# A change to a kernel

A Trainium2 kernel in raw Bass. Each change is traced through the code before it is run; then its result is given, and at the end why.

## The inputs

The reference program's inputs, by name, type and shape:

~~~text
L0_attn_x: float32 [2, 4096, 512]
L0_attn_time_maa_x: float32 [512]
L0_attn_time_maa: float32 [4, 1, 1, 512]
L0_attn_maa_w1: float32 [128, 512]
L0_attn_maa_w2: float32 [4, 32, 512]
L0_attn_decay_w1: float32 [64, 512]
L0_attn_decay_w2: float32 [64, 512]
L0_attn_aaa_w1: float32 [16, 512]
L0_attn_aaa_w2: float32 [16, 512]
L0_attn_kkk_w1: float32 [16, 512]
L0_attn_kkk_w2: float32 [16, 512]
L0_attn_gate_w1: float32 [128, 512]
L0_attn_gate_w2: float32 [128, 512]
L0_attn_ma_w1: float32 [16, 512]
L0_attn_ma_w2: float32 [16, 512]
L0_attn_mk_w1: float32 [16, 512]
L0_attn_mk_w2: float32 [16, 512]
L0_attn_time_decay: float32 [512]
L0_attn_time_faaaa: float32 [512]
L0_attn_time_aaaaa: float32 [512]
L0_attn_time_misc_a: float32 [512]
L0_attn_time_misc_k: float32 [512]
L0_attn_Wr: float32 [512, 512]
L0_attn_Wk: float32 [512, 512]
L0_attn_Wv: float32 [512, 512]
L0_attn_Wo: float32 [512, 512]
L0_attn_ln_w: float32 [512]
L0_attn_ln_b: float32 [512]
L0_ffn_weight_q: int8 [512, 512]
L0_ffn_weight_scale: float32 [512]
L0_ffn_bias: float32 [512]
~~~

## The kernel

This version passes the check below. Parts that the changes do not touch are left out, as marked.

~~~python
from contextlib import ExitStack
import concourse.bass as bass
from concourse import mybir
F32 = mybir.dt.float32
BF16 = mybir.dt.bfloat16
I32 = mybir.dt.int32
ALU = mybir.AluOpType
ACT = mybir.ActivationFunctionType
AX = mybir.AxisListType
P = 128
HS = 32
CHUNK = 32
HALF = CHUNK // 2
TB = 64
DECAY_SCALE = -0.6065306597126334
LN_EPS = 1e-5
GN_EPS = 64e-5
KK_FLOOR = 1e-24
SIG_FLOOR = 2.0 ** -60
SS_SCALE = 2.0 ** 20
LN_SS_SCALE = 20 * 0.6931471805599453
Q_EPS = 1e-6
ROUND = 1.5 * 2.0 ** 23
ONE_WA, ONE_MA, ONE_MK = 80, 112, 48
def count(i, per_tile, k):
    return i * per_tile + k
def rwkv_ffn_kernel(nc, a, out):
    B, T, C = a["x"].shape
    KB = C // P
    QH = P // HS
    NC = TB // CHUNK
    G = KB * B * NC
    GS = KB * B
    TOK = B * TB
    W = KB * TOK
    NT = T // TB
    assert TOK == P and W == 512 and C % P == 0
    with ExitStack() as ctx:
        def sb(name, shape, dt=F32):
            return ctx.enter_context(nc.sbuf_tensor(name, shape, dt))
        def sem(name):
            return ctx.enter_context(nc.semaphore(name))
# ... lines 43 to 53 left out
        AAA, MA, KKK, MK = range(4)
# ... lines 55 to 64 left out
        mask_half = sb("mask_half", [P, CHUNK])
# ... lines 66 to 81 left out
        XWA, XK, XV, XRG = range(4)
# ... lines 83 to 102 left out
        def in_spare(groups):
            lo_, hi_ = spare_used[0], spare_used[0] + groups * HS
            assert hi_ <= KB * C * 2
            spare_used[0] = hi_
            return spare[:, lo_:hi_].rearrange("p (g t) -> p g t", t=HS)
        plast = sb("plast", [P, G, 2])
        vT2 = sb("vT2", [P, G, 2, HS])
        vT = sb("vT", [P, G, HS])
        vT_raw = in_spare(G)
        v_sum = sb("v_sum", [P, G])
        qk = in_spare(G)
        qkT = sb("qkT", [P, G, HS])
        rk = sb("rk", [P, G])
        km = sb("km", [P, G, 3, CHUNK])
        first = sb("first", [P, G, 4, CHUNK])
        pw = sb("pw", [P, G, 2, CHUNK])
        pt = in_spare(G)
        te = in_spare(G)
        bt2, kt2 = (in_spare(2 * G).rearrange("p (g h) t -> p g h t", h=2) for _ in range(2))
        tx = sb("tx", [P, G, CHUNK])
        rhs_sb = sb("rhs_sb", [P, GS, HS])
        u2 = sb("u2", [P, GS, 2, HS])
        state = [sb(f"state{n}", [P, GS, HS]) for n in range(2)]
        s_old2 = sb("s_old2", [P, GS, 2, HS])
        gate = sb("gate", [P, W])
        rkv = sb("rkv", [P, W])
        xres = sb("xres", [P, C])
        y_sb, yc, ysq = sb("y_sb", [P, W]), sb("yc", [P, W]), sb("ysq", [P, W])
        gn_var = sb("gn_var", [P, G])
        gn_rstd = sb("gn_rstd", [P, W])
        bn2, mv2, rs2 = sb("bn2", [P, 6]), sb("mv2", [P, 2]), sb("rs2", [P, 2])
        x2n = sb("x2n", [P, C])
        qs = sb("qs", [P, 3])
        q_bf = sb("q_bf", [P, C], BF16)
        qT = sb("qT", [P, KB, TOK], BF16)
        x2b = sb("x2b", [P, C])
        o_sb = sb("o_sb", [P, C])
        fb = [ctx.enter_context(nc.psum_tensor(f"bank{n}", [P, 512], F32)) for n in range(4)]
        bank_a, bank_b = (ctx.enter_context(nc.psum_tensor(f"bank_{n}", [P, 1024], F32)) for n in "ab")
        MIX_BANK = (1, 3, 2, 0)
        (x_loaded, res_loaded, stored, mix_loaded, project_loaded, loaded, zeroed, pool_const, const_done, masks_done,
         ffn_done) = (
            sem(n) for n in ("x_loaded", "res_loaded", "stored", "mix_loaded", "project_loaded", "loaded", "zeroed",
                             "pool_const", "const_done", "masks_done", "ffn_done"))
        (p_xT, p_lo, p_xm, p_hid, p_hg, p_z, p_gates, p_k, p_v, p_r) = (
            sem(f"p_{n}") for n in "xT lo xm hid hg z gates k v r".split())
        (v_st1, v_shift1, v_xx, v_mix, v_xm, v_w, v_cum, v_kk, v_sqT, v_kss, v_ss, v_rn, v_kkn, v_a, v_b,
         v_wm, v_k, v_q) = (
            sem(f"v_{n}") for n in
            "st1 shift1 xx mix xm w cum kk sqT kss ss rn kkn a b wm k q".split())
        (a_xn, a_carry, a_xT, a_lo, a_hid, a_hg, a_z, a_sig, a_a, a_ma, a_mk, a_k, a_sq, a_lnsig, a_p, a_pinv,
         a_lnss, a_rn, a_ew, a_v, a_r) = (
            sem(f"a_{n}") for n in
            "xn carry xT lo hid hg z sig a ma mk k sq lnsig p pinv lnss rn ew v r".split())
        g_rs1, g_xm, g_keep, g_kp, g_kz, g_kkp = (sem(f"g_{n}") for n in "rs1 xm keep kp kz kkp".split())
        (p_sb, p_sk, p_pw, p_t4, p_t, p_rhs, p_u, p_s, p_g) = (
            sem(f"p_{n}") for n in "sb sk pw t4 t rhs u s g".split())
        (v_pl, v_vraw, v_vsum, v_vT, v_qkT, v_rk, v_blT, v_klT, v_pm, v_km, v_e, v_ptT, v_sums, v_te, v_t4, v_tx,
         v_teT, v_t, v_rhs, v_state, v_rkv) = (
            sem(f"v_{n}") for n in
            "pl vraw vsum vT qkT rk blT klT pm km e ptT sums te t4 tx teT t rhs state rkv".split())
        a_pw, a_u, a_y, a_g, a_b2, a_k2, a_vT2 = (sem(f"a_{n}") for n in "pw u y g b2 k2 vT2".split())
        g_qk, g_qkf, g_rkv = (sem(f"g_{n}") for n in "qk qkf rkv".split())
        sold = sem("sold")
        p_o, p_qT, p_ffn = (sem(f"p_{n}") for n in "o qT ffn".split())
        (v_ysqT, v_yvar, v_yrs, v_z1, v_yg, v_x2, v_st2, v_x2n, v_qs, v_q1, v_q2, v_ffn) = (
            sem(f"v_{n}") for n in "ysqT yvar yrs z1 yg x2 st2 x2n qs q1 q2 ffn".split())
        a_ysq, a_lnv, a_rstd, a_affine, a_qT = (sem(f"a_{n}") for n in "ysq lnv rstd affine qT".split())
        g_z3, g_rs2, g_x2b, g_out = (sem(f"g_{n}") for n in "z3 rs2 x2b out".split())
        x_tiles = a["x"].rearrange("b (n t) c -> n b t c", t=TB)
        out_tiles = out.rearrange("b (n t) c -> n b t c", t=TB)
        def rows(name):
            return a[name].rearrange("(k p) n -> p k n", p=P)
        R1 = a["decay_w1"].shape[1]
        R2 = a["aaa_w1"].shape[1]
        RG = a["maa_w2"].shape[1]
        LIN = 64
        assert R1 <= LIN and R2 <= 16 and RG == HS
        mix_loads = [(maa_x[:], a["time_maa_x"]), (maa[:], a["time_maa"]), (w_maa1[:], rows("maa_w1"))] + [
            (w_maa2[RG * g:RG * (g + 1), :], a["maa_w2"][g]) for g in range(4)]
        mix_padded_loads = [
            (w_hwa[:, :, 0:R1], rows("decay_w1")),
            (w_hwa[:, :, LIN:LIN + R2], rows("aaa_w1")),
# ... lines 186 to 211 left out
        MIX_LOADED = 16 * (len(mix_loads) + len(mix_padded_loads))
        PROJECT_LOADED = 16 * len(project_loads)
        LOADED = 16 * len(other_loads)
        block = ctx.enter_context(nc.Block())
        def quad(h):
            return slice(HS * h, HS * h + HS)
        def two_heads(h):
            return slice(2 * HS * h, 2 * HS * h + 2 * HS)
        def pairs(bank):
            return bank[:].rearrange("p (g j t) -> p g j t", j=2, t=CHUNK)
        RHS, OUT, NEW, SOL = range(4)
        def step_bank(c):
            return (bank_b, bank_a)[c]
        def step_part(c, part):
            return step_bank(c)[:].rearrange("p (g j t) -> p g j t", j=4, t=CHUNK)[:, :, part, :]
        POWERS = 3
        @block.sync
        def _(sp):
            def load_x(i):
                sp.wait_ge(a_xn, count(i, 1, 0))
                for b in range(B):
                    sp.dma_start(xin[b * TB:(b + 1) * TB, :], x_tiles[i, b]).then_inc(x_loaded, 16)
            def load_residual(m):
                sp.wait_ge(stored, count(m, 32, 0))
                sp.wait_ge(g_x2b, count(m, 1, 0))
                sp.wait_ge(v_x2n, count(m, 1, 0))
                for b in range(B):
                    sp.dma_start(xres[b * TB:(b + 1) * TB, :], x_tiles[m, b]).then_inc(res_loaded, 16)
            def store(m):
                sp.wait_ge(g_out, count(m, 1, 1))
                for b in range(B):
                    sp.dma_start(out_tiles[m, b], o_sb[b * TB:(b + 1) * TB, :]).then_inc(stored, 16)
            for b in range(B):
                sp.dma_start(xin[b * TB:(b + 1) * TB, :], x_tiles[0, b]).then_inc(x_loaded, 16)
            for dst, src in mix_loads:
                sp.dma_start(dst, src).then_inc(mix_loaded, 16)
            sp.wait_ge(zeroed, 2)
            for dst, src in mix_padded_loads:
                sp.dma_start(dst, src).then_inc(mix_loaded, 16)
            sp.wait_ge(zeroed, 5)
            for dst, src in project_loads:
                sp.dma_start(dst, src).then_inc(project_loaded, 16)
            for dst, src in other_loads:
                sp.dma_start(dst, src).then_inc(loaded, 16)
            for b in range(B):
                sp.dma_start(xres[b * TB:(b + 1) * TB, :], x_tiles[0, b]).then_inc(res_loaded, 16)
            for j in range(1, 4):
                load_x(j)
# ... lines 260 to 263 left out
            for n in range(NT - 4, NT):
                store(n)
                if n < NT - 1:
                    load_residual(n + 1)
            sp.wait_ge(stored, 32 * NT)
        @block.gpsimd
        def _(pool):
            steps = [0]
            def then(ins):
                steps[0] += 1
                ins.then_inc(pool_const, 1)
                pool.wait_ge(pool_const, steps[0])
            def keep(t, base, per_row, per_col, compare=ALU.is_ge, fill=0.0):
                then(pool.affine_select(out=t, in_=t, compare_op=compare, fill=fill, base=base,
                                        pattern=[[per_col, t.shape[1]]], channel_multiplier=per_row))
            def constants():
# ... lines 280 to 301 left out
                then(pool.memset(chunk_reset[:].rearrange("p (g t) -> p g t", t=CHUNK)[:, :, 0:1], 0.0))
                pool.memset(state[0][:], 0.0).then_inc(v_state, 1)
                pool.memset(xT[:, :, :, 0:1], 0.0).then_inc(const_done, 1)
            def masks():
# ... lines 306 to 322 left out
                nc.gpsimd.tensor_tensor(first[:, :, 1, HALF:], ident_half[:].unsqueeze(1).to_broadcast([P, G, HALF]),
                                        ident_half[:].unsqueeze(1).to_broadcast([P, G, HALF]),
                                        ALU.mult).then_inc(pool_const, 1)
                nc.gpsimd.tensor_tensor(aq[:, :, 2, :], ident32[:].unsqueeze(1).to_broadcast([P, G, HS]),
                                        ident32[:].unsqueeze(1).to_broadcast([P, G, HS]),
                                        ALU.mult).then_inc(masks_done, 1)
            def by_chunk(t):
                return t[:].rearrange("p (g t) -> p g t", t=CHUNK)
            def mul(out_, in0, in1):
                return nc.gpsimd.tensor_tensor(out_, in0, in1, ALU.mult)
            def add(out_, in0, in1):
                return nc.gpsimd.tensor_tensor(out_, in0, in1, ALU.add)
            def norm_rstd(i):
                pool.wait_ge(v_st1, count(i, 3, 3))
                nc.gpsimd.tensor_tensor(rs1[:, 1:2], rs1[:, 0:1], minus_half[:], ALU.pow).then_inc(g_rs1, 1)
            def mixed_inputs(i, first, last):
                for n in range(first, last + 1):
                    pool.wait_ge(v_xm, count(i, 4, n + 1))
                    add(xm[n][:], xm[n][:], xT[:, :, :, 1:]).then_inc(g_xm, 1)
            def kept_keys(i):
                pool.wait_ge(v_k, count(i, 1, 0))
                pool.wait_ge(a_a, count(i, 1, 1))
                pool.wait_ge(a_ma, count(i, 1, 1))
                mul(kept[:], ga[:], gma[:]).then_inc(g_keep, 1)
            def undecayed(i):
                pool.wait_ge(a_pinv, count(i, 1, 1))
                mul(kmod[:], by_chunk(kraw), pinv[:, :, 1:]).then_inc(g_kp, 1)
                pool.wait_ge(v_kkn, count(i, 1, 1))
                mul(kkp[:], by_chunk(kk), pinv[:, :, 1:]).then_inc(g_kkp, 1)
                pool.wait_ge(g_kp, count(i, 1, 1))
                pool.wait_ge(a_ew, count(i, 1, 1))
                mul(kmod[:], kmod[:], by_chunk(z)).then_inc(g_kz, 1)
            def bonus(m):
                pool.wait_ge(v_q, count(m, 1, 1))
                mul(qk, aq[:, :, 1, :], kt[:]).then_inc(g_qk, 1)
            def weighted_bonus(m):
                pool.wait_ge(v_qkT, count(m, 1, 1))
                by_block = qkT[:].rearrange("p (k n) t -> p k n t", k=KB)
                mul(by_block, by_block, faaaa_T[:].unsqueeze(2).to_broadcast([P, KB, B * NC, HS])).then_inc(g_qkf, 1)
            def bonus_values(m):
                pool.wait_ge(v_rk, count(m, 1, 1))
                mul(qkT[:], vT_raw, rk[:].unsqueeze(2).to_broadcast([P, G, HS])).then_inc(g_rkv, 1)
            def decayed_state(m):
                pool.wait_ge(v_pl, count(m, 1, 1))
                pool.wait_ge(v_state, count(m, NC, 1))
                pl = plast[:].rearrange("p (g c) h -> p g c h", c=NC)[:, :, 0, :].unsqueeze(3).to_broadcast(
                    [P, GS, 2, HS])
                mul(s_old2[:], state[0][:].unsqueeze(2).to_broadcast([P, GS, 2, HS]), pl).then_inc(sold, 1)
            def add_bonus(n):
                pool.wait_ge(a_affine, count(n, 1, 1))
                add(yc[:], yc[:], rkv[:]).then_inc(g_z3, 1)
            def norm2_rstd(n):
                pool.wait_ge(v_st2, count(n, 3, 3))
                nc.gpsimd.tensor_tensor(rs2[:, 1:2], rs2[:, 0:1], minus_half[:], ALU.pow).then_inc(g_rs2, 1)
            def residual_bias(n):
                add(x2b[:], xres[:], ffn_bias[:]).then_inc(g_x2b, 1)
            def finish_rows(n):
                pool.wait_ge(g_x2b, count(n, 1, 1))
                pool.wait_ge(v_ffn, count(n, 1, 1))
                add(o_sb[:], o_sb[:], x2b[:]).then_inc(g_out, 1)
            def tile_step(i, mix=True, project=True, solve=True, finish=True):
                j, m, n = i + 1, i - 1, i - 2
                if mix:
                    norm_rstd(j)
                if project:
                    kept_keys(i)
                if solve:
                    decayed_state(m)
                    bonus(m)
                if finish:
                    add_bonus(n)
                if solve:
                    weighted_bonus(m)
                if project:
                    undecayed(i)
                if solve:
                    bonus_values(m)
                if finish:
                    norm2_rstd(n)
                    residual_bias(n)
                if mix:
                    mixed_inputs(j, XWA, XRG)
                if finish:
                    finish_rows(n)
            constants()
            tile_step(-1, project=False, solve=False, finish=False)
            masks()
            tile_step(0, solve=False, finish=False)
            pool.wait_ge(masks_done, 1)
            pool.wait_ge(loaded, LOADED)
            pool.wait_ge(ffn_done, 2)
            tile_step(1, finish=False)
# ... lines 415 to 420 left out
        def _(act):
            def run(out_, in_, func, **kw):
                return nc.scalar.activation(out_, in_, func, **kw)
            def normalised(i):
                act.wait_ge(v_shift1, count(i, 1, 1))
                act.wait_ge(p_xT, count(i, 1, 0))
                run(xn[:], xin[:], ACT.Identity, scale=rs1[:, 1:2], bias=shift1[:]).then_inc(a_xn, 1)
            def front_transposed(i):
                act.wait_ge(g_xm, count(i, 4, 0))
                act.wait_ge(v_mix, count(i, 1, 0))
                run(xT[:, :, :, 0:1], xT[:, :, :, TB:TB + 1], ACT.Copy).then_inc(a_carry, 1)
                act.wait_ge(a_carry, count(i, 1, 1))
                act.wait_ge(p_xT, count(i, 1, 1))
                run(xT[:, :, :, 1:], fb[3][:].rearrange("p (k b t) -> p k b t", k=KB, b=B),
                    ACT.Copy).then_inc(a_xT, 1)
            def low_rank(i):
                act.wait_ge(p_lo, count(i, 1, 1))
                run(lo[:], fb[3][:, 0:TOK], ACT.Tanh).then_inc(a_lo, 1)
            def hidden(i, n):
                act.wait_ge(p_hid, count(i, 2, n + 1))
                if n == 0:
                    run(hid[0][0:LIN, :], fb[3][0:LIN, 0:TOK], ACT.Tanh)
                    run(hid[0][LIN:, :], fb[3][LIN:, 0:TOK], ACT.Identity, bias=one_wa[LIN:, :]).then_inc(a_hid, 1)
                else:
                    run(hid[1][0:HS, :], fb[2][0:HS, 0:TOK], ACT.Tanh)
                    run(hid[1][HS:, :], fb[2][HS:LIN, 0:TOK], ACT.Identity, bias=one_k[HS:LIN, :]).then_inc(a_hid, 1)
            def gate_hidden(i):
                act.wait_ge(p_hg, count(i, 1, 1))
                run(hid[2][:], fb[1][:, 0:TOK], ACT.Tanh).then_inc(a_hg, 1)
            def keys(i):
                act.wait_ge(p_k, count(i, 1, 1))
                act.wait_ge(g_kp, count(i, 1, 0))
                run(kraw[:], fb[0][:], ACT.Copy, scale=-1.0).then_inc(a_k, 1)
            def decay_gate(i):
                act.wait_ge(p_z, count(i, 1, 1))
                run(z[:], fb[0][:], ACT.Copy).then_inc(a_z, 1)
                run(sig[:], fb[0][:], ACT.Sigmoid).then_inc(a_sig, 1)
            def squares(i):
                act.wait_ge(v_kk, count(i, 1, 1))
                act.wait_ge(v_sqT, count(i, 1, 0))
                run(sq[:], kk[:], ACT.Square).then_inc(a_sq, 1)
            def a_gate(i):
                act.wait_ge(p_gates, count(i, 1, 1))
                act.wait_ge(v_b, count(i, 1, 0))
                run(ga[:], fb[0][:], ACT.Sigmoid, scale=-1.0).then_inc(a_a, 1)
            def ma_gate(i):
                act.wait_ge(p_gates, count(i, 1, 1))
                run(gma[:], fb[2][:], ACT.Sigmoid, scale=-1.0).then_inc(a_ma, 1)
            def mk_gate(i):
                act.wait_ge(p_gates, count(i, 1, 1))
                run(gmk[:], fb[3][:], ACT.Sigmoid).then_inc(a_mk, 1)
            def log_sigmoid(i):
                act.wait_ge(a_sig, count(i, 1, 1))
                act.wait_ge(v_w, count(i, 1, 0))
                run(lnsig[:], sig[:], ACT.Ln, bias=sig_floor[:]).then_inc(a_lnsig, 1)
            def log_squares(i):
                act.wait_ge(v_ss, count(i, 1, 1))
                run(kss[:], kss[:], ACT.Ln, scale=SS_SCALE).then_inc(a_lnss, 1)
            def exponentials(i):
                act.wait_ge(a_lnss, count(i, 1, 1))
                run(kss[:], kss[:], ACT.Exp, scale=-0.5, bias=ss_shift[:]).then_inc(a_rn, 1)
                act.wait_ge(v_cum, count(i, 1, 1))
                cum_c = cum[:].rearrange("p (g t) -> p g t", t=CHUNK)
                act.wait_ge(v_pl, count(i, 1, 0))
                run(pinv[:, :, 0:CHUNK], cum_c, ACT.Exp, scale=DECAY_SCALE).then_inc(a_pinv, 1)
                run(pdec[:, :, 0:CHUNK], cum_c, ACT.Exp, scale=-DECAY_SCALE).then_inc(a_p, 1)
            def key_decay(i):
                act.wait_ge(v_wm, count(i, 1, 1))
                run(z[:], z[:], ACT.Exp).then_inc(a_ew, 1)
            def queries(i):
                act.wait_ge(p_r, count(i, 1, 1))
                act.wait_ge(v_q, count(i, 1, 0))
                run(r_raw[:], fb[2][:].rearrange("p (g t) -> p g t", t=CHUNK), ACT.Copy).then_inc(a_r, 1)
            def values(i):
                act.wait_ge(p_v, count(i, 1, 1))
                act.wait_ge(v_vraw, count(i, 1, 0))
                run(val[:], fb[1][:], ACT.Copy).then_inc(a_v, 1)
            def power(m, k):
                act.wait_ge(p_pw, count(m, POWERS, k + 1))
                run(pw[:, :, 0, :], pairs(bank_a)[:, :, 0, :], ACT.Copy).then_inc(a_pw, 1)
            def by_parity(out_, in_):
                run(out_[:, :, 0, :], in_, ACT.Identity, scale=parity[:, 0:1])
                return run(out_[:, :, 1, :], in_, ACT.Identity, scale=parity[:, 1:2])
            def solution(m, c):
                act.wait_ge(p_u, count(m, NC, c + 1))
                by_parity(u2, step_part(c, SOL)).then_inc(a_u, 1)
            def removal_pairs(m):
                act.wait_ge(v_b, count(m, 1, 1))
                act.wait_ge(p_sb, count(m, 1, 0))
                by_parity(bt2, bt[:]).then_inc(a_b2, 1)
            def key_pairs(m):
                act.wait_ge(v_k, count(m, 1, 1))
                act.wait_ge(p_sk, count(m, 1, 0))
                by_parity(kt2, kt[:]).then_inc(a_k2, 1)
            def value_pairs(m):
                act.wait_ge(v_vT, count(m, 1, 1))
                act.wait_ge(p_s, count(m, NC, 0))
                by_parity(vT2, vT[:]).then_inc(a_vT2, 1)
            def outputs(m, c):
                act.wait_ge(v_state, count(m, NC, c + 2))
                act.wait_ge(v_z1, count(m, 1, 0))
                run(y_sb[:].rearrange("p (g c t) -> p g c t", c=NC, t=CHUNK)[:, :, c, :],
                    step_part(c, OUT), ACT.Copy).then_inc(a_y, 1)
            def output_gate(m):
                act.wait_ge(p_g, count(m, 1, 1))
                act.wait_ge(v_yg, count(m, 1, 0))
                run(gate[:], fb[2][:], ACT.Copy).then_inc(a_g, 1)
            def squared_heads(n):
                act.wait_ge(a_y, count(n, NC, NC))
                act.wait_ge(v_ysqT, count(n, 1, 0))
                run(ysq[:], y_sb[:], ACT.Square).then_inc(a_ysq, 1)
            def exp_tables():
                nc.scalar.preload_act_table_set("natural_log_exp_and_others")
            def log_variance(n):
                act.wait_ge(v_yvar, count(n, 1, 1))
                run(gn_var[:], gn_var[:], ACT.Ln, scale=1.0 / HS, bias=gn_eps[:]).then_inc(a_lnv, 1)
            def inverse_deviation(n):
                act.wait_ge(a_lnv, count(n, 1, 1))
                run(gn_var[:], gn_var[:], ACT.Exp, scale=-0.5).then_inc(a_rstd, 1)
            def head_affine(n):
                act.wait_ge(v_z1, count(n, 1, 1))
                for k in range(KB):
                    c = slice(k * TOK, (k + 1) * TOK)
                    ins = run(yc[:, c], yc[:, c], ACT.Identity, scale=ln_w[:, k:k + 1], bias=ln_b[:, k:k + 1])
                ins.then_inc(a_affine, 1)
            def quantised(n):
                act.wait_ge(p_qT, count(n, 1, 1))
                run(qT[:], fb[1][:].bitcast(BF16)[:, 0:W].rearrange("p (k t) -> p k t", k=KB),
                    ACT.Copy).then_inc(a_qT, 1)
            def tile_step(i, mix=True, project=True, solve=True, finish=True):
                j, m, n = i + 1, i - 1, i - 2
                if solve:
                    removal_pairs(m)
                    key_pairs(m)
                if project:
                    keys(i)
                if finish:
                    squared_heads(n)
                if project:
                    ma_gate(i)
                    a_gate(i)
# ... lines 562 to 583 left out
                    values(i)
                if mix:
                    front_transposed(j)
                if project:
                    log_squares(i)
                    exp_tables()
                    key_decay(i)
                    exponentials(i)
                if mix:
                    low_rank(j)
                if project:
                    queries(i)
                if solve:
                    solution(m, 0)
                    output_gate(m)
                if project:
                    gate_hidden(i)
                if solve:
                    solution(m, 1)
                if finish:
                    quantised(n)
                if mix:
                    hidden(j, 0)
                    hidden(j, 1)
                if solve:
                    outputs(m, 0)
                    outputs(m, 1)
            act.wait_ge(const_done, 1)
            tile_step(-1, project=False, solve=False, finish=False)
            tile_step(0, solve=False, finish=False)
            act.wait_ge(ffn_done, 1)
# ... lines 615 to 621 left out
        def _(dve):
            V = nc.vector
            def tt(out_, in0, in1, op):
                return V.tensor_tensor(out_, in0, in1, op)
            def by_chunk(t):
                return t[:].rearrange("p (g t) -> p g t", t=CHUNK)
# ... lines 628 to 635 left out
            def norm_shift(i):
                dve.wait_ge(g_rs1, count(i, 1, 1))
                dve.wait_ge(a_xn, count(i, 1, 0))
                V.scalar_tensor_tensor(shift1[:], mv1[:, 0:1], -1.0, rs1[:, 1:2], ALU.mult,
                                       ALU.mult).then_inc(v_shift1, 1)
            def shift_mix(i):
                dve.wait_ge(a_xT, count(i, 1, 1))
                tt(xx[:], xT[:, :, :, 0:TB], xT[:, :, :, 1:], ALU.subtract).then_inc(v_xx, 1)
                dve.wait_ge(v_xx, count(i, 1, 1))
                for k in range(KB):
                    ins = V.scalar_tensor_tensor(mix[:, k], xx[:, k], maa_x[:, k:k + 1], xT[:, k, :, 1:],
                                                 ALU.mult, ALU.add)
                ins.then_inc(v_mix, 1)
            def mixed_inputs(i, first, last):
                for n in range(first, last + 1):
                    dve.wait_ge(p_xm, count(i, 1, 1))
                    g = (1, 2, 3, 0)[n]
                    bank = fb[MIX_BANK[n]]
                    for k in range(KB):
                        ins = V.scalar_tensor_tensor(
                            xm[n][:, k], bank[:, k * TOK:(k + 1) * TOK].rearrange("p (b t) -> p b t", b=B),
                            maa[:, g, k:k + 1], xx[:, k], ALU.add, ALU.mult)
                    ins.then_inc(v_xm, 1)
            def removal_keys(i):
                dve.wait_ge(p_gates, count(i, 1, 1))
                dve.wait_ge(a_k, count(i, 1, 1))
                tt(kk[:], fb[1][:], kraw[:], ALU.subtract).then_inc(v_kk, 1)
            def decay_sums(i):
                dve.wait_ge(a_sig, count(i, 1, 1))
                V.tensor_tensor_scan(cum[:, ::-1], chunk_reset[:], sig[:, ::-1], 0.0, ALU.mult,
                                     ALU.add).then_inc(v_cum, 1)
            def key_norm(i):
                dve.wait_ge(a_sq, count(i, 1, 1))
                V.transpose(by_chunk(rn), by_chunk(sq)).then_inc(v_sqT, 1)
                dve.wait_ge(v_sqT, count(i, 1, 1))
                V.tensor_reduce(kss[:], by_chunk(rn), AX.X, ALU.add).then_inc(v_kss, 1)
                dve.wait_ge(v_kss, count(i, 1, 1))
                V.tensor_scalar(kss[:], kss[:], KK_FLOOR, None, ALU.max).then_inc(v_ss, 1)
            def key_decay(i):
                dve.wait_ge(a_lnsig, count(i, 1, 1))
                tt(z[:], z[:], lnsig[:], ALU.min).then_inc(v_w, 1)
                dve.wait_ge(v_w, count(i, 1, 1))
                dve.wait_ge(a_mk, count(i, 1, 1))
                V.scalar_tensor_tensor(z[:], z[:], -0.5, gmk[:], ALU.add, ALU.mult).then_inc(v_wm, 1)
            def removal_directions(i):
                dve.wait_ge(a_rn, count(i, 1, 1))
                V.transpose(by_chunk(rn), kss[:].unsqueeze(2).to_broadcast([P, G, CHUNK])).then_inc(v_rn, 1)
                dve.wait_ge(v_rn, count(i, 1, 1))
                tt(kk[:], kk[:], rn[:], ALU.mult).then_inc(v_kkn, 1)
            def undecayed(i):
                dve.wait_ge(g_kkp, count(i, 1, 1))
                V.scalar_tensor_tensor(bt[:], by_chunk(ga), -1.0, kkp[:], ALU.add, ALU.mult).then_inc(v_b, 1)
                dve.wait_ge(g_keep, count(i, 1, 1))
                dve.wait_ge(g_kz, count(i, 1, 1))
                V.scalar_tensor_tensor(kt[:], by_chunk(kept), -1.0, kmod[:], ALU.add, ALU.mult).then_inc(v_k, 1)
            def decayed(i):
                dve.wait_ge(v_kkn, count(i, 1, 1))
                dve.wait_ge(a_p, count(i, 1, 1))
                dve.wait_ge(p_rhs, count(i, NC, 0))
                tt(aq[:, :, 0, :], by_chunk(kk), pdec[:, :, 0:CHUNK], ALU.mult).then_inc(v_a, 1)
                dve.wait_ge(a_r, count(i, 1, 1))
                tt(aq[:, :, 1, :], r_raw[:], pdec[:, :, 1:], ALU.mult).then_inc(v_q, 1)
            def enter(m):
                dve.wait_ge(a_pinv, count(m, 1, 1))
                tt(plast[:], pinv[:, :, 0:1].to_broadcast([P, G, 2]), parity[:].unsqueeze(1).to_broadcast([P, G, 2]),
                   ALU.mult).then_inc(v_pl, 1)
            def token_major_values(m):
                dve.wait_ge(a_v, count(m, 1, 1))
                V.transpose(vT_raw, by_chunk(val)).then_inc(v_vraw, 1)
                dve.wait_ge(v_vraw, count(m, 1, 1))
                V.tensor_reduce(v_sum[:], vT_raw, AX.X, ALU.add).then_inc(v_vsum, 1)
                dve.wait_ge(v_vsum, count(m, 1, 1))
                V.scalar_tensor_tensor(vT[:], v_sum[:].unsqueeze(2).to_broadcast([P, G, HS]), -1.0 / HS, vT_raw,
                                       ALU.mult, ALU.add).then_inc(v_vT, 1)
            def token_major_keys(m):
                dve.wait_ge(v_k, count(m, 1, 1))
                V.transpose(km[:, :, 2, :], kt[:]).then_inc(v_klT, 1)
                V.transpose(first[:, :, 3, :], bt[:]).then_inc(v_blT, 1)
            def scores_b(m):
                dve.wait_ge(p_sb, count(m, 1, 1))
                tt(first[:, :, 0:3:2, :], pairs(bank_a), mask_b[:].unsqueeze(1).to_broadcast([P, G, 2, CHUNK]),
                   ALU.mult).then_inc(v_pm, 1)
                tt(first[:, :, 1, 0:HALF], pairs(bank_a)[:, :, 0, HALF:],
                   mask_half[:, 0:HALF].unsqueeze(1).to_broadcast([P, G, HALF]), ALU.mult).then_inc(v_e, 1)
                dve.wait_ge(v_pm, count(m, 1, 1))
                V.transpose(pt, first[:, :, 0, :]).then_inc(v_ptT, 1)
            def scores_k(m):
                dve.wait_ge(p_sk, count(m, 1, 1))
                tt(km[:, :, 0:2, :], pairs(bank_b), mask_k[:].unsqueeze(1).to_broadcast([P, G, 2, CHUNK]),
                   ALU.mult).then_inc(v_km, 1)
            def power(m, k):
                dve.wait_ge(p_pw, count(m, POWERS, k + 1))
                dve.wait_ge(a_pw, count(m, POWERS, k + 1))
                V.transpose(pt, pairs(bank_a)[:, :, 0, :]).then_inc(v_ptT, 1)
                before = first if k == 0 else pw
                tt(pw[:, :, 1, :], pairs(bank_a)[:, :, 1, :], before[:, :, 1, :], ALU.add).then_inc(v_sums, 1)
            def half_inverse(m):
                dve.wait_ge(p_t4, count(m, 1, 1))
                tt(te[:, :, HALF:], bank_a[:, 0:G * CHUNK].rearrange("p (g t) -> p g t", t=CHUNK)[:, :, 0:HALF],
                   pw[:, :, 1, 0:HALF], ALU.add).then_inc(v_te, 1)
                tt(pw[:, :, 1, HALF:], bank_a[:, 0:G * CHUNK].rearrange("p (g t) -> p g t", t=CHUNK)[:, :, HALF:],
                   pw[:, :, 1, HALF:], ALU.add).then_inc(v_t4, 1)
                dve.wait_ge(v_te, count(m, 1, 1))
                V.transpose(pt, te).then_inc(v_teT, 1)
                dve.wait_ge(v_t4, count(m, 1, 1))
                tt(tx[:].rearrange("p g (a t) -> p g a t", a=2),
                   pw[:, :, 1, HALF:].unsqueeze(2).to_broadcast([P, G, 2, HALF]),
                   mask_half[:].rearrange("p (a t) -> p a t", a=2).unsqueeze(1).to_broadcast([P, G, 2, HALF]),
                   ALU.mult).then_inc(v_tx, 1)
            def inverse(m):
                dve.wait_ge(p_t, count(m, 1, 1))
                dve.wait_ge(v_tx, count(m, 1, 1))
                tt(tx[:, :, HALF:], bank_a[:, 0:G * HALF].rearrange("p (g t) -> p g t", t=HALF), tx[:, :, HALF:],
                   ALU.add).then_inc(v_t, 1)
            def right_hand_sides(m, c):
                dve.wait_ge(p_rhs, count(m, NC, c + 1))
                V.transpose(rhs_sb[:], step_part(c, RHS)).then_inc(v_rhs, 1)
            def update_state(m, c):
                dve.wait_ge(p_s, count(m, NC, c + 1))
                V.transpose(state[(c + 1) % 2][:], step_part(c, NEW)).then_inc(v_state, 1)
            def decayed_state(m):
                dve.wait_ge(v_state, count(m, NC, 2))
                pl = plast[:].rearrange("p (g c) h -> p g c h", c=NC)[:, :, 1, :].unsqueeze(3).to_broadcast(
                    [P, GS, 2, HS])
                tt(s_old2[:], state[1][:].unsqueeze(2).to_broadcast([P, GS, 2, HS]), pl, ALU.mult).then_inc(sold, 1)
            def bonus_sums(m):
                dve.wait_ge(g_qkf, count(m, 1, 1))
                V.tensor_reduce(rk[:], qkT[:], AX.X, ALU.add).then_inc(v_rk, 1)
            def bonus_rows(m):
                dve.wait_ge(g_qk, count(m, 1, 1))
                V.transpose(qkT[:], qk).then_inc(v_qkT, 1)
            def bonus(m):
                dve.wait_ge(g_rkv, count(m, 1, 1))
                dve.wait_ge(g_z3, count(m, 1, 0))
                V.transpose(by_chunk(rkv), qkT[:]).then_inc(v_rkv, 1)
            def head_variance(n):
                dve.wait_ge(a_ysq, count(n, 1, 1))
                V.transpose(by_chunk(gn_rstd), by_chunk(ysq)).then_inc(v_ysqT, 1)
                dve.wait_ge(v_ysqT, count(n, 1, 1))
                V.tensor_reduce(gn_var[:], by_chunk(gn_rstd), AX.X, ALU.add).then_inc(v_yvar, 1)
            def head_norm(n):
                dve.wait_ge(a_rstd, count(n, 1, 1))
                V.transpose(by_chunk(gn_rstd), gn_var[:].unsqueeze(2).to_broadcast([P, G, CHUNK])).then_inc(v_yrs, 1)
                dve.wait_ge(v_yrs, count(n, 1, 1))
                tt(yc[:], y_sb[:], gn_rstd[:], ALU.mult).then_inc(v_z1, 1)
            def gate_heads(n):
                dve.wait_ge(g_z3, count(n, 1, 1))
                dve.wait_ge(a_g, count(n, 1, 1))
                tt(yc[:], yc[:], gate[:], ALU.mult).then_inc(v_yg, 1)
            def residual(n):
                dve.wait_ge(p_o, count(n, 1, 1))
                dve.wait_ge(res_loaded, count(n, 32, 32))
                tt(xres[:], fb[0][:], xres[:], ALU.add).then_inc(v_x2, 1)
                dve.wait_ge(v_x2, count(n, 1, 1))
                V.bn_stats(bn2[:], xres[:]).then_inc(v_st2, 1)
                dve.wait_ge(v_st2, count(n, 3, 1))
                V.memset(rs2[:], 0.0)
                V.bn_aggr(mv2[:], bn2[:]).then_inc(v_st2, 1)
                dve.wait_ge(v_st2, count(n, 3, 2))
                V.tensor_scalar(rs2[:, 0:1], mv2[:, 1:2], LN_EPS, None, ALU.add).then_inc(v_st2, 1)
            def quantiser(n):
                dve.wait_ge(g_rs2, count(n, 1, 1))
                V.tensor_scalar(x2n[:], xres[:], mv2[:, 0:1], rs2[:, 1:2], ALU.subtract, ALU.mult).then_inc(v_x2n, 1)
                dve.wait_ge(v_x2n, count(n, 1, 1))
                V.tensor_reduce(qs[:, 0:1], x2n[:], AX.X, ALU.max, apply_absolute_value=True).then_inc(v_qs, 1)
                dve.wait_ge(v_qs, count(n, 3, 1))
                V.tensor_scalar(qs[:, 1:2], qs[:, 0:1], Q_EPS, 1.0 / 127.0, ALU.max, ALU.mult).then_inc(v_qs, 1)
                dve.wait_ge(v_qs, count(n, 3, 2))
                V.reciprocal(qs[:, 2:3], qs[:, 1:2]).then_inc(v_qs, 1)
            def quantised_rows(n):
                dve.wait_ge(v_qs, count(n, 3, 3))
                V.tensor_scalar(x2n[:], x2n[:], qs[:, 2:3], ROUND, ALU.mult, ALU.add).then_inc(v_q1, 1)
                dve.wait_ge(v_q1, count(n, 1, 1))
                V.tensor_scalar(q_bf[:], x2n[:], ROUND, 127.0, ALU.subtract, ALU.min).then_inc(v_q2, 1)
            def feed_forward(n):
                dve.wait_ge(p_ffn, count(n, 1, 1))
                V.scalar_tensor_tensor(o_sb[:], fb[1][:], qs[:, 1:2], ffn_scale[:], ALU.mult,
                                       ALU.mult).then_inc(v_ffn, 1)
            def tile_step(i, mix=True, project=True, solve=True, finish=True):
                j, m, n = i + 1, i - 1, i - 2
# ... lines 816 to 847 left out
                if mix:
                    shift_mix(j)
                if solve:
                    half_inverse(m)
                    inverse(m)
                if project:
                    removal_directions(i)
                if solve:
                    right_hand_sides(m, 0)
                    bonus_sums(m)
                if finish:
                    residual(n)
                if solve:
                    update_state(m, 0)
                    decayed_state(m)
                if mix:
                    mixed_inputs(j, XWA, XWA)
                if finish:
                    quantiser(n)
                if solve:
                    right_hand_sides(m, 1)
                if finish:
                    quantised_rows(n)
                if mix:
                    mixed_inputs(j, XK, XV)
                if solve:
                    bonus(m)
                if mix:
                    mixed_inputs(j, XRG, XRG)
                if project:
                    undecayed(i)
# ... lines 879 to 891 left out
            V.memset(te, 0.0)
            V.transpose(faaaa_T[:], faaaa[:].unsqueeze(2).to_broadcast([P, KB, HS])).then_inc(ffn_done, 1)
            dve.wait_ge(masks_done, 1)
            tile_step(1, finish=False)
# ... lines 896 to 901 left out
        def _(pe):
            mm = nc.tensor.matmul
            def full(bank, weights, x, blocks, n=TOK):
                for o in blocks:
                    for k in range(KB):
                        ins = mm(bank[:, o * n:(o + 1) * n], weights[:, k, o * P:(o + 1) * P],
                                 x[:, k].rearrange("p b t -> p (b t)"), start=(k == 0), stop=(k == KB - 1))
                return ins
            def second(bank, weights, hidden, blocks):
                for o in blocks:
                    ins = mm(bank[:, o * TOK:(o + 1) * TOK], weights[:, o * P:(o + 1) * P], hidden[:],
                             start=True, stop=True)
                return ins
            def systems(groups):
                return [(n, g, quad(h)) for n, g in groups for h in range(QH)]
            ALL = systems([(g, g) for g in range(G)])
            def head_pairs(groups):
                return [(n, g, two_heads(h)) for n, g in groups for h in range(QH // 2)]
            def step_systems(c):
                return systems([(j, j * NC + c) for j in range(GS)])
            def step_pairs(c):
                return head_pairs([(j, j * NC + c) for j in range(GS)])
            def both(t):
                return t.rearrange("p h t -> p (h t)")
            def transposed_input(i):
                pe.wait_ge(a_xn, count(i, 1, 1))
                pe.wait_ge(a_mk, count(i, 1, 0))
                for k in range(KB):
                    ins = nc.tensor.transpose(fb[3][:, k * TOK:(k + 1) * TOK], xn[:, k * P:(k + 1) * P], ident[:])
                ins.then_inc(p_xT, 1)
            def low_rank(i):
                pe.wait_ge(v_mix, count(i, 1, 1))
                full(fb[3], w_maa1, mix, [0]).then_inc(p_lo, 1)
            def mixed_inputs(i):
                pe.wait_ge(a_lo, count(i, 1, 1))
                pe.wait_ge(a_hg, count(i, 1, 0))
                pe.wait_ge(a_r, count(i, 1, 0))
                pe.wait_ge(a_sig, count(i, 1, 0))
                if i >= 2:
                    pe.wait_ge(a_g, count(i - 2, 1, 1))
                if i >= 3:
                    pe.wait_ge(v_x2, count(i - 3, 1, 1))
                for o in range(KB):
                    for n in (XWA, XK, XV, XRG):
                        g = quad((1, 2, 3, 0)[n])
                        ins = mm(fb[MIX_BANK[n]][:, o * TOK:(o + 1) * TOK], w_maa2[g, o * P:(o + 1) * P], lo[g, :],
                                 start=True, stop=True)
                ins.then_inc(p_xm, 1)
            def hidden(i, n):
                x, w = ((xm[XWA], w_hwa), (xm[XK], w_hk))[n]
                pe.wait_ge(g_xm, count(i, 4, n + 1))
                pe.wait_ge(v_xm, count(i, 4, n + 2))
                full(fb[(3, 2)[n]], w, x, [0]).then_inc(p_hid, 1)
            def keys(i, blocks):
                if blocks[0] == 0:
                    pe.wait_ge(g_xm, count(i, 4, XK + 1))
                    pe.wait_ge(v_xm, count(i, 4, XRG + 1))
                ins = full(fb[0], w_k, xm[XK], blocks)
                if blocks[-1] == KB - 1:
                    ins.then_inc(p_k, 1)
            def gates(i):
# ... lines 963 to 965 left out
                if i >= 3:
                    pe.wait_ge(v_ffn, count(i - 3, 1, 1))
                for o in range(KB):
                    for n in (AAA, MA, KKK, MK):
# ... lines 970 to 975 left out
            def decay_gate(i):
                pe.wait_ge(a_a, count(i, 1, 1))
                second(fb[0], w_dec2, hid[0], range(KB)).then_inc(p_z, 1)
            def queries(i, blocks):
                if blocks[0] == 0:
                    pe.wait_ge(g_xm, count(i, 4, XRG + 1))
                    pe.wait_ge(a_ma, count(i, 1, 1))
                ins = full(fb[2], w_r, xm[XRG], blocks)
                if blocks[-1] == KB - 1:
                    ins.then_inc(p_r, 1)
            def gate_hidden(i):
                pe.wait_ge(a_v, count(i, 1, 1))
                full(fb[1], w_gate1, xm[XRG], [0]).then_inc(p_hg, 1)
            def values(i, blocks):
                if blocks[0] == 0:
                    pe.wait_ge(g_xm, count(i, 4, XV + 1))
                    pe.wait_ge(v_kk, count(i, 1, 1))
                ins = full(fb[1], w_v, xm[XV], blocks)
                if blocks[-1] == KB - 1:
                    ins.then_inc(p_v, 1)
            def output_gate(m):
                pe.wait_ge(a_hg, count(m, 1, 1))
                pe.wait_ge(a_r, min(count(m + 1, 1, 1), NT))
                second(fb[2], w_gate2, hid[2], range(KB)).then_inc(p_g, 1)
            def scores(bank, keys_):
                for n, g, q in head_pairs([(g, g) for g in range(G)]):
                    ins = mm(bank[q, 64 * n:64 * n + 64], both(keys_[q, g]),
                             both(aq[q, g, 0:2]), start=True, stop=True)
                return ins
            def scores_b(m):
                pe.wait_ge(v_q, count(m, 1, 1))
                pe.wait_ge(a_b2, count(m, 1, 1))
                pe.wait_ge(a_y, count(m, NC, 0))
                scores(bank_a, bt2).then_inc(p_sb, 1)
            def scores_k(m):
                pe.wait_ge(a_k2, count(m, 1, 1))
                scores(bank_b, kt2).then_inc(p_sk, 1)
            def power(m, k):
                if k == 0:
                    pe.wait_ge(v_e, count(m, 1, 1))
                else:
                    pe.wait_ge(v_sums, count(m, POWERS, k))
                pe.wait_ge(v_ptT, count(m, POWERS + 1, k + 1))
                source = first if k == 0 else pw
                for n, g, q in ALL:
# ... lines 1021 to 1023 left out
            def half_inverse(m):
                pe.wait_ge(v_sums, count(m, POWERS, POWERS))
                pe.wait_ge(v_ptT, count(m, POWERS + 1, POWERS + 1))
                for n, g, q in ALL:
                    ins = mm(bank_a[q, CHUNK * n:CHUNK * (n + 1)], pt[q, g, :], pw[q, g, 1, :], start=True, stop=True)
                ins.then_inc(p_t4, 1)
            def inverse(m):
                pe.wait_ge(v_teT, count(m, 1, 1))
                pe.wait_ge(v_t4, count(m, 1, 1))
                for n, g, q in ALL:
                    ins = mm(bank_a[q, HALF * n:HALF * (n + 1)], pt[q, g, :], pw[q, g, 1, HALF:], start=True, stop=True)
                ins.then_inc(p_t, 1)
            def from_values(m, c):
                bank = step_bank(c)
                if c == 0:
                    pe.wait_ge(a_vT2, count(m, 1, 1))
                    pe.wait_ge(v_klT, count(m, 1, 1))
                    pe.wait_ge(v_km, count(m, 1, 1))
                if c == 1:
                    pe.wait_ge(v_t, count(m, 1, 1))
# ... lines 1044 to 1046 left out
            def from_state(m, c):
                bank = step_bank(c)
                pe.wait_ge(sold, count(m, NC, c + 1))
                for j, g, q in step_pairs(c):
                    ins = mm(bank[q, 4 * CHUNK * j:4 * CHUNK * j + 3 * CHUNK], both(s_old2[q, j]),
                             aq[q, g].rearrange("p j t -> p (j t)"), start=False, stop=False, skip_group_check=True)
                ins.then_inc(p_rhs, 1)
# ... lines 1054 to 1079 left out
            def quantised(n):
                pe.wait_ge(v_q2, count(n, 1, 1))
                pe.wait_ge(v_xm, min(count(n + 3, 4, XWA + 1), 4 * NT))
                pe.wait_ge(a_hg, min(count(n + 2, 1, 1), NT))
                for k in range(KB):
                    ins = nc.tensor.transpose(fb[1][:].bitcast(BF16)[:, k * TOK:(k + 1) * TOK],
                                              q_bf[:, k * P:(k + 1) * P], ident_bf[:])
                ins.then_inc(p_qT, 1)
            def feed_forward(n):
                pe.wait_ge(a_qT, count(n, 1, 1))
                for k in range(KB):
                    ins = mm(fb[1][:], qT[:, k, :], w_ffn[:, k, :], start=(k == 0), stop=(k == KB - 1))
                ins.then_inc(p_ffn, 1)
# ... lines 1093 to 1172 left out
def kernel(**inputs):
# ... lines 1174 to 1176 left out
    def turned(v):
        return np.ascontiguousarray(np.asarray(v).T)
    def by_channel(v):
        v = np.asarray(v)
        v = v.reshape(*v.shape[:-1], v.shape[-1] // P, P)
        return np.ascontiguousarray(np.moveaxis(v, -1, 0))
# ... lines 1183 to 1197 left out
    for n, v in laid.items():
        arrays[f"in_{n}"] = v
        args[n] = nc.dram_tensor(f"in_{n}", v.shape, mybir.dt.from_np(v.dtype), kind="ExternalInput").ap()
    out = nc.dram_tensor("out", laid["x"].shape, F32, kind="ExternalOutput").ap()
# ... lines 1202 to 1205 left out
~~~

## The check

Each version is built for the chip and then run in the instruction-level simulator with its race detector on. The run must end, and the outputs must be finite and agree with the reference within bounds. A version can fail by a data race, a semaphore race, a deadlock, NaN or inf, wrong values, a read of memory that it has not written, or a refusal by the build. The simulator fills memory that was never written with NaN and refuses most reads of bytes that still belong to an earlier tile.

## Change 1, to the kernel above

~~~diff
--- before.py
+++ after.py
@@ -131,6 +131,7 @@
         gn_var = sb("gn_var", [P, G])
         gn_rstd = sb("gn_rstd", [P, W])
         bn2, mv2, rs2 = sb("bn2", [P, 6]), sb("mv2", [P, 2]), sb("rs2", [P, 2])
+        shift2 = sb("shift2", [P, 1])
         x2n = sb("x2n", [P, C])
         qs = sb("qs", [P, 3])
         q_bf = sb("q_bf", [P, C], BF16)
@@ -157,17 +158,17 @@
         g_rs1, g_xm, g_keep, g_kp, g_kz, g_kkp = (sem(f"g_{n}") for n in "rs1 xm keep kp kz kkp".split())
         (p_sb, p_sk, p_pw, p_t4, p_t, p_rhs, p_u, p_s, p_g) = (
             sem(f"p_{n}") for n in "sb sk pw t4 t rhs u s g".split())
-        (v_pl, v_vraw, v_vsum, v_vT, v_qkT, v_rk, v_blT, v_klT, v_pm, v_km, v_e, v_ptT, v_sums, v_te, v_t4, v_tx,
+        (v_pl, v_vraw, v_vsum, v_vT, v_qkT, v_rk, v_blT, v_klT, v_pm, v_km, v_e, v_ptT, v_sums, v_te, v_t4,
          v_teT, v_t, v_rhs, v_state, v_rkv) = (
             sem(f"v_{n}") for n in
-            "pl vraw vsum vT qkT rk blT klT pm km e ptT sums te t4 tx teT t rhs state rkv".split())
+            "pl vraw vsum vT qkT rk blT klT pm km e ptT sums te t4 teT t rhs state rkv".split())
         a_pw, a_u, a_y, a_g, a_b2, a_k2, a_vT2 = (sem(f"a_{n}") for n in "pw u y g b2 k2 vT2".split())
-        g_qk, g_qkf, g_rkv = (sem(f"g_{n}") for n in "qk qkf rkv".split())
+        g_qk, g_qkf, g_rkv, g_tx = (sem(f"g_{n}") for n in "qk qkf rkv tx".split())
         sold = sem("sold")
         p_o, p_qT, p_ffn = (sem(f"p_{n}") for n in "o qT ffn".split())
-        (v_ysqT, v_yvar, v_yrs, v_z1, v_yg, v_x2, v_st2, v_x2n, v_qs, v_q1, v_q2, v_ffn) = (
-            sem(f"v_{n}") for n in "ysqT yvar yrs z1 yg x2 st2 x2n qs q1 q2 ffn".split())
-        a_ysq, a_lnv, a_rstd, a_affine, a_qT = (sem(f"a_{n}") for n in "ysq lnv rstd affine qT".split())
+        (v_ysqT, v_yvar, v_yrs, v_z1, v_yg, v_x2, v_st2, v_shift2, v_qs, v_q1, v_q2, v_ffn) = (
+            sem(f"v_{n}") for n in "ysqT yvar yrs z1 yg x2 st2 shift2 qs q1 q2 ffn".split())
+        a_ysq, a_lnv, a_rstd, a_affine, a_qT, a_x2n = (sem(f"a_{n}") for n in "ysq lnv rstd affine qT x2n".split())
         g_z3, g_rs2, g_x2b, g_out = (sem(f"g_{n}") for n in "z3 rs2 x2b out".split())
         x_tiles = a["x"].rearrange("b (n t) c -> n b t c", t=TB)
         out_tiles = out.rearrange("b (n t) c -> n b t c", t=TB)
@@ -234,7 +235,7 @@
             def load_residual(m):
                 sp.wait_ge(stored, count(m, 32, 0))
                 sp.wait_ge(g_x2b, count(m, 1, 0))
-                sp.wait_ge(v_x2n, count(m, 1, 0))
+                sp.wait_ge(a_x2n, count(m, 1, 0))
                 for b in range(B):
                     sp.dma_start(xres[b * TB:(b + 1) * TB, :], x_tiles[m, b]).then_inc(res_loaded, 16)
             def store(m):
@@ -352,6 +353,13 @@
                 pool.wait_ge(g_kp, count(i, 1, 1))
                 pool.wait_ge(a_ew, count(i, 1, 1))
                 mul(kmod[:], kmod[:], by_chunk(z)).then_inc(g_kz, 1)
+            def spread_inverse(m):
+                pool.wait_ge(v_t4, count(m, 1, 1))
+                pool.wait_ge(p_u, count(m, NC, 0))
+                nc.gpsimd.tensor_tensor(tx[:].rearrange("p g (a t) -> p g a t", a=2),
+                   pw[:, :, 1, HALF:].unsqueeze(2).to_broadcast([P, G, 2, HALF]),
+                   mask_half[:].rearrange("p (a t) -> p a t", a=2).unsqueeze(1).to_broadcast([P, G, 2, HALF]),
+                   ALU.mult).then_inc(g_tx, 1)
             def bonus(m):
                 pool.wait_ge(v_q, count(m, 1, 1))
                 mul(qk, aq[:, :, 1, :], kt[:]).then_inc(g_qk, 1)
@@ -396,6 +404,7 @@
                 if project:
                     undecayed(i)
                 if solve:
+                    spread_inverse(m)
                     bonus_values(m)
                 if finish:
                     norm2_rstd(n)
@@ -543,6 +552,10 @@
                     c = slice(k * TOK, (k + 1) * TOK)
                     ins = run(yc[:, c], yc[:, c], ACT.Identity, scale=ln_w[:, k:k + 1], bias=ln_b[:, k:k + 1])
                 ins.then_inc(a_affine, 1)
+            def normalised_rows(n):
+                act.wait_ge(v_shift2, count(n, 1, 1))
+                act.wait_ge(v_q2, count(n, 1, 0))
+                run(x2n[:], xres[:], ACT.Identity, scale=rs2[:, 1:2], bias=shift2[:]).then_inc(a_x2n, 1)
             def quantised(n):
                 act.wait_ge(p_qT, count(n, 1, 1))
                 run(qT[:], fb[1][:].bitcast(BF16)[:, 0:W].rearrange("p (k t) -> p k t", k=KB),
@@ -596,6 +609,8 @@
                 if solve:
                     solution(m, 0)
                     output_gate(m)
+                if finish:
+                    normalised_rows(n)
                 if project:
                     gate_hidden(i)
                 if solve:
@@ -737,14 +752,9 @@
                    pw[:, :, 1, HALF:], ALU.add).then_inc(v_t4, 1)
                 dve.wait_ge(v_te, count(m, 1, 1))
                 V.transpose(pt, te).then_inc(v_teT, 1)
-                dve.wait_ge(v_t4, count(m, 1, 1))
-                tt(tx[:].rearrange("p g (a t) -> p g a t", a=2),
-                   pw[:, :, 1, HALF:].unsqueeze(2).to_broadcast([P, G, 2, HALF]),
-                   mask_half[:].rearrange("p (a t) -> p a t", a=2).unsqueeze(1).to_broadcast([P, G, 2, HALF]),
-                   ALU.mult).then_inc(v_tx, 1)
             def inverse(m):
                 dve.wait_ge(p_t, count(m, 1, 1))
-                dve.wait_ge(v_tx, count(m, 1, 1))
+                dve.wait_ge(g_tx, count(m, 1, 1))
                 tt(tx[:, :, HALF:], bank_a[:, 0:G * HALF].rearrange("p (g t) -> p g t", t=HALF), tx[:, :, HALF:],
                    ALU.add).then_inc(v_t, 1)
             def right_hand_sides(m, c):
@@ -793,10 +803,13 @@
                 V.bn_aggr(mv2[:], bn2[:]).then_inc(v_st2, 1)
                 dve.wait_ge(v_st2, count(n, 3, 2))
                 V.tensor_scalar(rs2[:, 0:1], mv2[:, 1:2], LN_EPS, None, ALU.add).then_inc(v_st2, 1)
+            def norm2_shift(n):
+                dve.wait_ge(g_rs2, count(n, 1, 1))
+                dve.wait_ge(a_x2n, count(n, 1, 0))
+                V.scalar_tensor_tensor(shift2[:], mv2[:, 0:1], -1.0, rs2[:, 1:2], ALU.mult,
+                                       ALU.mult).then_inc(v_shift2, 1)
             def quantiser(n):
-                dve.wait_ge(g_rs2, count(n, 1, 1))
-                V.tensor_scalar(x2n[:], xres[:], mv2[:, 0:1], rs2[:, 1:2], ALU.subtract, ALU.mult).then_inc(v_x2n, 1)
-                dve.wait_ge(v_x2n, count(n, 1, 1))
+                dve.wait_ge(a_x2n, count(n, 1, 1))
                 V.tensor_reduce(qs[:, 0:1], x2n[:], AX.X, ALU.max, apply_absolute_value=True).then_inc(v_qs, 1)
                 dve.wait_ge(v_qs, count(n, 3, 1))
                 V.tensor_scalar(qs[:, 1:2], qs[:, 0:1], Q_EPS, 1.0 / 127.0, ALU.max, ALU.mult).then_inc(v_qs, 1)
@@ -860,6 +873,8 @@
                 if solve:
                     update_state(m, 0)
                     decayed_state(m)
+                if finish:
+                    norm2_shift(n)
                 if mix:
                     mixed_inputs(j, XWA, XWA)
                 if finish:
~~~

### Trace

1. The diff, hunk by hunk.
 - Adds `shift2`, SBUF `[P, 1]`.
 - Semaphores: `v_tx` goes and `g_tx` comes; `v_x2n` becomes `v_shift2`; `a_x2n` is added.
 - SP `load_residual`: the wait on `v_x2n` becomes one on `a_x2n`.
 - Pool: new `spread_inverse(m)` reads `pw[:, :, 1, HALF:]` and `mask_half`, writes `tx`, increments `g_tx`.
 - Pool `tile_step`: `spread_inverse(m)` placed after `undecayed(i)`, before `bonus_values(m)`.
 - ACT: new `normalised_rows(n)` reads `xres`, `rs2`, `shift2`, writes `x2n`; called after `output_gate(m)`, before `gate_hidden(i)`.
 - DVE `half_inverse`: the `tx` product and its `v_t4` wait leave; `inverse` waits on `g_tx`.
 - DVE: new `norm2_shift(n)` writes `shift2`; `quantiser` loses its `x2n` write and waits on `a_x2n`; `norm2_shift` is called after `decayed_state(m)`.

2. Space and names. `shift2` adds 4 bytes of data per partition, so no sum is needed. Semaphores: the printed unpackings hold 11+10+18+21+6+9+21+7+3+1+3+12+5+4 = 131 before; two leave and three arrive, giving 132, against the 256 that the Trainium skill gives per NeuronCore. The tuple lengths match their strings: the v list drops `v_tx` and `tx` together, and `x2n` becomes `shift2` on both sides. No printed line still names `v_tx` or `v_x2n`. Closed.

3. Operands of the Pool instruction. `tx`, `pw` and `mask_half` are all SBUF tensors, so the rule that GpSimd cannot touch PSUM is kept. The shapes agree: `[P, G, 2, HALF]` for all three, with G = KB·B·NC = 4·2·2 = 16 (W = 512 and TOK = 128 give KB = 4, and TOK = B·TB gives B = 2). `mask_half` is written in lines left out of the Pool constants or masks, which this step does not judge.

4. Ordering of the `tx` bytes. Is the read of `pw[:, :, 1, HALF:]` ordered after its write? `pool.wait_ge(v_t4, count(m, 1, 1))` is met only by `half_inverse(m)`'s second `tt`. The write of `tx` over the previous tile's readers is guarded by `p_u >= count(m, NC, 0)`; the solution matmuls are in left-out lines. DVE's `inverse(m)` waits for `g_tx` before reading `tx`, and the next tile's `power` writes to `pw` come later on DVE than that wait. As data ordering this closes.

5. Order of the queues around `g_tx`. Does anything that Pool awaits before `spread_inverse(m)` depend on `g_tx`? Pool's `tile_step` runs, in order, `kept_keys(i)`, `decayed_state(m)`, `bonus(m)`, `weighted_bonus(m)`, `undecayed(i)`, then `spread_inverse(m)`. In `undecayed(i)` stands `pool.wait_ge(v_kkn, count(i, 1, 1))`. The only increment of `v_kkn` is in DVE `removal_directions(i)`: `tt(kk[:], kk[:], rn[:], ALU.mult).then_inc(v_kkn, 1)`.
 DVE's `tile_step` prints `half_inverse(m)`, `inverse(m)`, then `if project: removal_directions(i)`. `inverse(m)` now holds `dve.wait_ge(g_tx, count(m, 1, 1))`.

6. By hand for the first trips.
 - `tile_step(0, solve=False, finish=False)` on Pool: no `spread_inverse`; `undecayed(0)` waits `v_kkn >= 1`. A DVE step with solve off has no `inverse`, so `removal_directions(0)` can lift `v_kkn` to 1. No trouble here.
 - `tile_step(1, finish=False)`, printed for both Pool and DVE: i = 1, m = 0. Pool enters `undecayed(1)` and waits `a_pinv >= 2`, then `v_kkn >= 2`. At this point `v_kkn` is 1 and `g_tx` is 0.
 - DVE runs `half_inverse(0)`, lifting `v_t4` to 1, then enters `inverse(0)`: `p_t >= 1` is within PE's reach, since it needs `v_teT` and `v_t4`; `g_tx >= count(0, 1, 1) = 1` is not met.
 - `g_tx` reaches 1 only from `spread_inverse(0)`, which Pool issues after `undecayed(1)`. `v_kkn` reaches 2 only from `removal_directions(1)`, which DVE issues after `inverse(0)`.
 Pool waits for DVE and DVE waits for Pool.

7. Could something break the cycle? Waits on one engine's stream are met in the order in which that stream holds them, so neither `spread_inverse(0)` nor `removal_directions(1)` can overtake the wait before it. Could Pool already stand past `undecayed(1)`? No: count 2 on `v_kkn` needs a second `removal_directions`. Left-out DVE lines 816 to 847 precede `shift_mix`; the second `removal_directions` call is printed after `inverse`, and a duplicate call for the same tile would contradict the one-per-tile counts. In the version before, `v_tx` came from DVE itself, so this `inverse` did not depend on Pool getting past `undecayed(i)`. A middle trip i, m = i − 1 repeats the same pair (`v_kkn >= i + 1` against `g_tx >= i`), but is not reached. The final trip with project off would be free of it, also not reached.

8. The second half of the diff, `normalised_rows`. Algebra: `rs·x + (−mean·rs)` equals `(x − mean)·rs`. `shift2` is written after `g_rs2`, and ACT waits on `v_shift2`. The earlier `x2n` reader is covered by `v_q2 >= count(n, 1, 0)`. `shift2` reuse is covered by `a_x2n >= count(n, 1, 0)`. The next tile's writes to `rs2` and `mv2` in `residual(n+1)` follow `quantiser(n)`, which waits on `a_x2n`, and `norm2_shift(n)`, whose completion `a_x2n` implies. The `xres` reload now waits on `a_x2n`, after the last reader of the rows, with `g_x2b` covering Pool's read. No race found.

9. Could the ACT placement add another cycle? `normalised_rows(n)` needs `v_shift2`, behind DVE `update_state(m, 0)`, which needs `solution(m, 0)`, issued earlier on ACT. `output_gate(m)` needs `a_r` of tile i, issued earlier by `queries(i)`. The printed lines show no cycle here, PE's left-out order aside.

10. Weighing. The normalisation half holds on the printed lines. The move of the `tx` product to Pool behind `undecayed(i)` closes a wait cycle with DVE's `inverse(m)`, met on every schedule in `tile_step(1)`, before any finish work. The forecast is a hang: Pool held on `v_kkn >= 2`, DVE held on `g_tx >= 1`.

Verdict before the run: it deadlocks (chance of passing: 2 in 100).

### Result

The version deadlocked.

~~~text
DeadlockException: Deadlock detected!
simulate(): machine quiescent with 20 timeline(s) still parked — deadlock:
  core 0 I-101: parked on SemWait { wait: SyncWait { sync_type: semaphore, id: 139, ant_name: Some("a_xn"), wait_mode: sem_ge_imm, wait_value: Some(4), wait_reg: None }, receive_overhead_ns: 0 }
  core 0 I-10475: parked on SemWait { wait: SyncWait { sync_type: semaphore, id: 205, ant_name: Some("g_tx"), wait_mode: sem_ge_imm, wait_value: Some(1), wait_reg: None }, receive_overhead_ns: 7 }
  core 0 I-21180: parked on SemWait { wait: SyncWait { sync_type: semaphore, id: 191, ant_name: Some("v_t"), wait_mode: sem_ge_imm, wait_value: Some(1), wait_reg: None }, receive_overhead_ns: 12 }
[cut]
~~~

## Trying a fix

Steps 5 and 6 found this: I-10475 parked on `g_tx` >= 1 is DVE's `inverse(0)`; I-21180, on `v_t` >= 1, is likely PE's `solve_step(0, 0)`. The list is cut before Pool's wait. `spread_inverse(m)` must precede `undecayed(i)`; after `weighted_bonus(m)` it stays on Pool.

~~~diff
--- before.py
+++ after.py
@@ -402,8 +402,8 @@
                 if solve:
                     weighted_bonus(m)
+                    spread_inverse(m)
                 if project:
                     undecayed(i)
                 if solve:
-                    spread_inverse(m)
                     bonus_values(m)
                 if finish:
~~~

Before `undecayed(i)`, `spread_inverse(m)` itself needs only `v_t4` of tile m and the previous tile's `p_u`, both due before DVE's `inverse(m)`. Then `g_tx` frees DVE for `removal_directions(i)`, and `v_kkn` frees Pool. No count or space changes. The remaining risk is `normalised_rows(n)` ahead of ACT's `gate_hidden(i)`: if left-out PE code places `mixed_inputs(j)` before the first state update, a second cycle shows. A pass is likelier. Chance of passing: 86 in 100.

The patched version passed the check.

The pass confirms that the printed cycle is gone and that no second cycle shows behind `normalised_rows(n)`; it was not run on a chip. The patch cures the fault and keeps both halves of the change, but the `g_kp` product now stands behind `v_t4`. "`spread_inverse(m)` must precede `undecayed(i)`" is too strong: `removal_directions(i)` ahead of `inverse(m)` on DVE would also break the printed cycle.

## Why change 1 failed

The deciding rule comes from the code: waits and increments stand in each engine's program order, and neither engine can skip its wait. In the original kernel the `tx` product stood in DVE's `half_inverse`, ahead of `inverse`, so `v_tx` waited for no Pool instruction behind `undecayed(1)`. A chip would hang too, since the Trainium skill names unsatisfiable semaphore waits as a cause of hangs (not run).

The trace in hindsight. Steps 5 and 6 decided it and hold. Step 5's list of Pool's calls leaves out `norm_rstd(j)` and `add_bonus(n)`, which also stand before `undecayed(i)`; the finding does not turn on them. Recounted: 131 semaphores before, 132 after; G = 4·2·2 = 16.

The message bears out step 6 that `p_t` was within reach, because the `g_tx` wait follows the `p_t` wait in `inverse`. Pool's wait on `v_kkn >= 2` is read from the code, as the printed text does not show it.

Step 4's `p_u` guard, step 7's view of the left-out DVE lines and step 9's PE order rested on unprinted lines. The patched version keeps `normalised_rows` where the change put it, and the simulator met no race or deadlock there.

To carry over. When an instruction moves to another engine's queue, list its own waits and every wait issued ahead of it there, and check that none needs, directly or through other engines, an increment which the consumer's engine issues after its new wait.
